# Fixed issue order for the first block: re-sequenced start-up work and per-block manual scheduling in a fused time-mix and GELU FFN kernel

A Trainium2 kernel in Tile, reviewed for correctness before it was run.

## The reference

~~~python
import numpy as np
import jax
import jax.numpy as jnp
def _softmax(x, axis=-1):
    return jax.nn.softmax(x, axis=axis)
def _gelu(x):
    return jax.nn.gelu(x, approximate=True)
def _silu(x):
    return jax.nn.silu(x)
def _sigmoid(x):
    return jax.nn.sigmoid(x)
def _layernorm(x, axis=-1, eps=1e-05):
    m = jnp.mean(x, axis=axis, keepdims=True)
    v = jnp.var(x, axis=axis, keepdims=True)
    return (x - m) / jnp.sqrt(v + eps)
def _scatter_add(tgt, idx, src, axis=0):
    return tgt.at[idx].add(src)
def _segment_sum(src, seg, n):
    return jax.ops.segment_sum(src, seg, n)
kernel_name = 'mk_prb_d1_jaxref_r4_ecfbfb'
def setup_inputs(seed: int=0):
    np.random.seed(seed)
    _w = jnp.asarray
    def _L0_attn_setup():
        import jax, jax.numpy as jnp
        import numpy as np
        DIM = 512
        HIDDEN = 704
        EPS = 1e-05
        key = jax.random.key(seed)
        ks = jax.random.split(key, 8)
        B, T = (4, 512)
        x = jax.random.normal(ks[0], (B, T, DIM), dtype=jnp.float32)
        Wk = jax.random.normal(ks[1], (HIDDEN, DIM), dtype=jnp.float32) / np.sqrt(DIM)
        Wr = jax.random.normal(ks[2], (HIDDEN, DIM), dtype=jnp.float32) / np.sqrt(DIM)
        Wv = jax.random.normal(ks[3], (DIM, HIDDEN), dtype=jnp.float32) / np.sqrt(HIDDEN)
        time_mix_k = jnp.ones((DIM,), dtype=jnp.float32)
        time_mix_r = jnp.ones((DIM,), dtype=jnp.float32)
        time_decay = jax.random.uniform(ks[4], (HIDDEN,), dtype=jnp.float32, minval=-0.1, maxval=-0.01)
        ln_gamma = jnp.ones((DIM,), dtype=jnp.float32)
        ln_beta = jnp.zeros((DIM,), dtype=jnp.float32)
        return {'x': x, 'time_mix_k': time_mix_k, 'time_mix_r': time_mix_r, 'Wk': Wk, 'Wr': Wr, 'Wv': Wv, 'time_decay': time_decay, 'ln_gamma': ln_gamma, 'ln_beta': ln_beta}
    _L0_attn_in = _L0_attn_setup()
    def _L0_ffn_setup():
        import jax, jax.numpy as jnp
        import numpy as np
        key = jax.random.key(seed)
        k1, k2, k3, k4, k5 = jax.random.split(key, 5)
        B, L, H, N = (2, 512, 512, 2048)
        x = jax.random.normal(k1, (B, L, H), dtype=jnp.float32)
        W0 = jax.random.normal(k2, (N, H), dtype=jnp.float32) * (1.0 / np.sqrt(H))
        bias0 = jax.random.normal(k3, (N,), dtype=jnp.float32) * 0.02
        W1 = jax.random.normal(k4, (H, N), dtype=jnp.float32) * (1.0 / np.sqrt(N))
        bias1 = jax.random.normal(k5, (H,), dtype=jnp.float32) * 0.02
        return {'x': x, 'W0': W0, 'bias0': bias0, 'W1': W1, 'bias1': bias1}
    _L0_ffn_in = _L0_ffn_setup()
    _d = {'L0_attn_x': _L0_attn_in['x'], 'L0_attn_time_mix_k': _L0_attn_in['time_mix_k'], 'L0_attn_time_mix_r': _L0_attn_in['time_mix_r'], 'L0_attn_Wk': _L0_attn_in['Wk'], 'L0_attn_Wr': _L0_attn_in['Wr'], 'L0_attn_Wv': _L0_attn_in['Wv'], 'L0_attn_time_decay': _L0_attn_in['time_decay'], 'L0_attn_ln_gamma': _L0_attn_in['ln_gamma'], 'L0_attn_ln_beta': _L0_attn_in['ln_beta'], 'L0_ffn_W0': _L0_ffn_in['W0'], 'L0_ffn_bias0': _L0_ffn_in['bias0'], 'L0_ffn_W1': _L0_ffn_in['W1'], 'L0_ffn_bias1': _L0_ffn_in['bias1']}
    _x0 = _d['L0_attn_x']
    _d['L0_attn_x'] = jax.random.normal(jax.random.fold_in(jax.random.key(seed), 1), (4, 1024, 512), dtype=_x0.dtype)
    del _x0
    return _d
def reference(L0_attn_x, L0_attn_time_mix_k, L0_attn_time_mix_r, L0_attn_Wk, L0_attn_Wr, L0_attn_Wv, L0_attn_time_decay, L0_attn_ln_gamma, L0_attn_ln_beta, L0_ffn_W0, L0_ffn_bias0, L0_ffn_W1, L0_ffn_bias1):
    def _L0_attn_ref(x, time_mix_k, time_mix_r, Wk, Wr, Wv, time_decay, ln_gamma, ln_beta):
        import jax, jax.numpy as jnp
        import numpy as np
        DIM = 512
        HIDDEN = 704
        EPS = 1e-05
        xx = jnp.concatenate([x[:, 1:2, :], x[:, :-1, :]], axis=1) - x
        k = jnp.einsum('btc,hc->bth', x + xx * time_mix_k, Wk)
        r = jnp.einsum('btc,hc->bth', x + xx * time_mix_r, Wr)
        w = jnp.exp(-jnp.exp(time_decay))
        def step(state, kr):
            k_t, r_t = kr
            state = state * w + jax.nn.relu(k_t)
            return (state, state * r_t)
        B = x.shape[0]
        init = jnp.zeros((B, HIDDEN), dtype=x.dtype)
        _, out = jax.lax.scan(step, init, (jnp.swapaxes(k, 0, 1), jnp.swapaxes(r, 0, 1)))
        out = jnp.swapaxes(out, 0, 1)
        out = jnp.einsum('bth,ch->btc', out, Wv)
        mu = jnp.mean(out, axis=-1, keepdims=True)
        var = jnp.var(out, axis=-1, keepdims=True)
        out = (out - mu) * jax.lax.rsqrt(var + EPS) * ln_gamma + ln_beta
        return out
    def _L0_ffn_ref(x, W0, bias0, W1, bias1):
        import jax, jax.numpy as jnp
        import numpy as np
        B, L, H = x.shape
        X = x.reshape(-1, H).astype(jnp.float16)
        D = jnp.dot(X.astype(jnp.float32), W0.T) + bias0
        D = jax.nn.gelu(D, approximate=False).astype(jnp.float16)
        E = jnp.dot(D.astype(jnp.float32), W1.T) + bias1
        return E.astype(jnp.float16).reshape(B, L, H)
    x = L0_attn_x
    xn = _layernorm(x, axis=-1)
    x = x + _L0_attn_ref(xn, L0_attn_time_mix_k, L0_attn_time_mix_r, L0_attn_Wk, L0_attn_Wr, L0_attn_Wv, L0_attn_time_decay, L0_attn_ln_gamma, L0_attn_ln_beta) + _L0_ffn_ref(xn, L0_ffn_W0, L0_ffn_bias0, L0_ffn_W1, L0_ffn_bias1)
    return x
~~~

## The kernel before

This version passed the check below.

~~~python
from collections import defaultdict
from contextlib import ExitStack
from functools import partial
import concourse.bass as bass
import concourse.tile as tile
from concourse import mybir
from concourse.masks import make_identity
from concourse._compat import with_exitstack
F16 = mybir.dt.float16
F32 = mybir.dt.float32
F32R = mybir.dt.float32r
I32 = mybir.dt.int32
AF = mybir.ActivationFunctionType
ALU = mybir.AluOpType
P = 128
EPS = 1e-5
@with_exitstack
def time_mix_and_gelu_ffn(
    ctx: ExitStack,
    tc: tile.TileContext,
    x: bass.AP,
    mix_k: bass.AP,
    mix_r: bass.AP,
    wkT: bass.AP,
    wrT: bass.AP,
    wvT: bass.AP,
    decay: bass.AP,
    gamma: bass.AP,
    beta: bass.AP,
    w0T: bass.AP,
    bias0: bass.AP,
    w1T: bass.AP,
    bias1: bass.AP,
    out: bass.AP,
):
    nc = tc.nc
    B, T, C = x.shape
    HID = wkT.shape[1]
    N = w0T.shape[1]
    TB = 512
    NS = TB // P
    NC = C // P
    NN = N // P
    Q = 32
    S = 4096.0
    MASK = -4096
    NF = HID // P
    H0 = NF * P
    HF = P // 2
    assert HID - H0 == HF and TB == C
    blocks = [(b, t) for b in range(B) for t in range(0, T, TB)]
    LAST = len(blocks) - 1
    def pool(name, bufs, **kw):
        return ctx.enter_context(tc.tile_pool(name=name, bufs=bufs, **kw))
    wide = pool("wide", 1)
    const = pool("const", 1)
    ps_mm = pool("ps_mm", 4, space=bass.MemoryType.PSUM)
    ps_e = pool("ps_e", 4, space=bass.MemoryType.PSUM)
    dram = pool("dram", 1, space=bass.MemoryType.DRAM)
    def part(name, dtype=F32R, tag="q", bufs=48):
        return wide.tile([P, TB], dtype, tag=tag, name=name, bufs=bufs)
    def temp(name):
        return const.tile([P, TB], F32, tag="s", name=name, bufs=5)
    def small(shape, tag, name, bufs=2):
        return const.tile(shape, F32, tag=tag, name=name, bufs=bufs)
    def bank(name):
        return ps_mm.tile([P, TB], F32, tag="mm", name=name)
    def tokens_of(i, s):
        b, t0 = blocks[i]
        return b, slice(t0 + s * P, t0 + (s + 1) * P)
    def load_x(i, name, amid=lambda: None):
        xs = const.tile([P, NS, C], F32, tag="x", name=f"{name}_{i}")
        for s in range(NS):
            if s == NS // 2:
                amid()
            b, rows = tokens_of(i, s)
            nc.sync.dma_start(xs[:, s, :], x[b, rows, :])
        return xs
    FIRST = 3
    sources = (wkT, wrT)
    raw_w = {}
    def load_raw(kind, h):
        w = part(f"w{'kr'[kind]}_{h}", F32)
        raw_w[kind, h] = w.rearrange("p (c k) -> p c k", c=NC)
        src = sources[kind].rearrange("(c p) k -> p c k", p=P)
        nc.sync.dma_start(raw_w[kind, h], src[:, :, h * P : (h + 1) * P])
    x_now = load_x(0, "x", lambda: [load_raw(0, h) for h in range(FIRST)])
    ident = part("ident", F32)[:, :P]
    make_identity(nc, ident)
    nhalf = const.tile([P, NS], F32, name="nhalf")
    nc.vector.memset(nhalf, -0.5)
    eps_sb = const.tile([P, 1], F32, name="eps_sb")
    nc.vector.memset(eps_sb, EPS)
    mix_rows = part("mix_rows", F32)[: 2 * NC, :P]
    mix_sb = const.tile([P, 2 * NC], F32, name="mix_sb")
    rest_sb = const.tile([P, 2 * NC], F32, name="rest_sb")
    mk_sb, mr_sb = mix_sb[:, :NC], mix_sb[:, NC:]
    ND = NF + 1
    late_rows = part("late_rows", F32)[: ND + NN, :P]
    nc.vector.memset(late_rows[:, HF:], 0.0)
    late_sb = const.tile([P, ND + NN], F32, name="late_sb")
    w_sb, b0_sb = late_sb[:, :ND], late_sb[:, ND:]
    def rows_of(ap):
        return ap.rearrange("(c p) -> c p", p=P)
    nc.scalar.dma_start(mix_rows[:NC], rows_of(mix_k))
    nc.scalar.dma_start(mix_rows[NC:], rows_of(mix_r))
    nc.scalar.dma_start(late_rows[:NF], rows_of(decay[:H0]))
    nc.scalar.dma_start(late_rows[NF:ND, :HF], decay[H0:].rearrange("(c p) -> c p", p=HF))
    nc.scalar.dma_start(late_rows[ND:], rows_of(bias0))
    for h in range(FIRST, NF):
        load_raw(0, h)
    for h in range(NF):
        load_raw(1, h)
    raw_half = part("raw_half", F32).rearrange("p (two c k) -> p two c k", two=2, c=NC)
    for kind, src in enumerate(sources):
        nc.sync.dma_start(
            raw_half[:, kind], src.rearrange("(c p) k -> p c k", p=P)[:, :, H0:]
        )
    wv_sb = const.tile([P, NF + 1, C], F32, name="wv_sb")
    gamma_sb = const.tile([P, C], F32, name="gamma_sb")
    beta_sb = const.tile([P, C], F32, name="beta_sb")
    b1_sb = const.tile([P, C], F32, name="b1_sb")
    def load_late_constants():
        for h in range(NF):
            nc.sync.dma_start(wv_sb[:, h, :], wvT[h * P : (h + 1) * P, :])
        for half in range(2):
            nc.sync.dma_start(wv_sb[half * HF : (half + 1) * HF, NF, :], wvT[H0:, :])
        nc.sync.dma_start(gamma_sb, gamma.partition_broadcast(P))
        nc.sync.dma_start(beta_sb, beta.partition_broadcast(P))
        nc.sync.dma_start(b1_sb, bias1.partition_broadcast(P))
    def split(hi, lo, raw):
        nc.scalar.copy(hi, raw)
        nc.vector.tensor_sub(lo, raw, hi.bitcast(F32))
    G = TB // P
    w0 = {}
    w0_raw = {}
    def load_w0(g, c, **home):
        w0_raw[c, g] = raw = part(f"w0raw_{g}_{c}", F32, **home)
        nc.sync.dma_start(raw, w0T[c * P : (c + 1) * P, g * TB : (g + 1) * TB])
    def split_w0(g, c):
        w0[c, g] = part(f"w0h_{c}_{g}"), part(f"w0l_{c}_{g}")
        split(*w0[c, g], w0_raw.pop((c, g)))
    w1_dram = [dram.tile([P, 2, C], F32R, name=f"w1d_{n}") for n in range(NN)]
    w1_raw = {}
    stores = []
    def store_weights():
        while stores:
            nc.sync.dma_start(*stores.pop(0))
    def load_w1_raw(n):
        w1_raw[n] = part(f"w1raw_{n}", F32)
        nc.sync.dma_start(w1_raw[n], w1T[n * P : (n + 1) * P, :])
    def load_w1(i, n):
        if i == LAST and n >= NN - 2:
            parts = [part(f"w1_{i}_{n}_{p}") for p in range(2)]
            for p in range(2):
                nc.sync.dma_start(parts[p].bitcast(F32), w1_dram[n][:, p, :].bitcast(F32))
            return parts
        w1 = wide.tile([P, 2, C], F32R, tag="w1", name=f"w1_{i}_{n}", bufs=2)
        if i == 0:
            split(w1[:, 0, :], w1[:, 1, :], w1_raw.pop(n))
            stores.append((w1_dram[n].bitcast(F32), w1.bitcast(F32)))
        else:
            nc.sync.dma_start(w1.bitcast(F32), w1_dram[n].bitcast(F32))
        return [w1[:, p, :] for p in range(2)]
    kr_dram = {
        (kind, h): [dram.tile([P, TB], F32R, name=f"krd_{kind}_{h}_{p}") for p in range(3)]
        for kind in range(2)
        for h in range(NF)
    }
    half_w = [part(f"half_w_{kind}", tag="half", bufs=2) for kind in range(2)]
    half_w = [w.rearrange("p (c two k) -> p c two k", c=NC, two=2) for w in half_w]
    def truncated(raw, name):
        u = temp(name)
        nc.vector.tensor_scalar(u.bitcast(I32), raw.bitcast(I32), MASK, None, ALU.bitwise_and)
        return u
    def split_kr(kind, h):
        raw = raw_w.pop((kind, h)).rearrange("p c k -> p (c k)")
        name = f"{kind}_{h}"
        u = truncated(raw, f"wu_{name}")
        d = temp(f"wd_{name}")
        nc.vector.tensor_sub(d, raw, u)
        terms = [part(f"wt_{name}_{p}", tag="kr", bufs=6) for p in range(3)]
        nc.scalar.copy(terms[0], u)
        nc.scalar.activation(terms[1], d, AF.Copy, scale=S)
        nc.vector.scalar_tensor_tensor(terms[2], d, -S, u, ALU.mult, ALU.add)
        for p in range(3):
            stores.append((kr_dram[kind, h][p].bitcast(F32), terms[p].bitcast(F32)))
    def split_half():
        u = truncated(raw_half.rearrange("p two c k -> p (two c k)"), "half_u")
        u = u.rearrange("p (two c k) -> p two c k", two=2, c=NC)
        for kind in range(2):
            nc.scalar.copy(half_w[kind][:, :, 0, :], u[:, kind])
            nc.vector.tensor_sub(half_w[kind][:, :, 1, :], raw_half[:, kind], u[:, kind])
    def load_kr(j, kind, h):
        terms = [part(f"kr_{j}_{kind}_{h}_{p}", tag="kr", bufs=6) for p in range(3)]
        for p in range(3):
            nc.sync.dma_start(terms[p].bitcast(F32), kr_dram[kind, h][p].bitcast(F32))
        return [t.rearrange("p (c k) -> p c k", c=NC) for t in terms]
    def split_x(raw, name):
        u = truncated(raw, f"u{name}")
        h, l, m = (part(f"{p}{name}") for p in "hlm")
        nc.scalar.copy(h, u)
        nc.vector.tensor_sub(l, raw, u)
        nc.vector.scalar_tensor_tensor(m, l.bitcast(F32), -S, u, ALU.mult, ALU.add)
        return h, l, m
    xnT = const.tile([P, NC, TB + 1], F32, name="xnT")
    last = const.tile([P, NC, 1], F32, name="last")
    carry = const.tile([P, NF + 1], F32, name="carry")
    def rstd_of(var, name):
        n = var.shape[1]
        r = small([P, n], f"rstd{n}", name)
        nc.gpsimd.tensor_scalar_add(r, var, EPS)
        nc.gpsimd.tensor_tensor(r, r, nhalf[:, :n], ALU.pow)
        return r
    def stats_of(mv, s, src, name):
        st6 = small([P, 6], "st6", name)
        nc.vector.bn_stats(st6, src)
        nc.vector.bn_aggr(mv[:, s, :], st6)
    def normalize(dst, src, mean, rstd):
        nc.vector.tensor_scalar(dst, src, mean, rstd, ALU.subtract, ALU.mult)
    norm = {}
    def norm_stats(i, xs):
        mv = small([P, NS, 2], "mv", f"mvx_{i}")
        for s in range(NS):
            stats_of(mv, s, xs[:, s, :], f"stx_{i}_{s}")
        norm[i] = mv, rstd_of(mv[:, :, 1], f"rx_{i}")
    def norm_apply(i, xs):
        mv, rstd = norm.pop(i)
        for s in range(NS):
            normalize(xs[:, s, :], xs[:, s, :], mv[:, s, 0:1], rstd[:, s : s + 1])
    def transposed(xn, first=0, end=(P // Q) ** 2):
        src = xn.rearrange("p s (c i a) -> p s c i a", c=NC, a=Q)
        dst = xnT[:, :, 1:].rearrange("p c (s j b) -> p s c j b", s=NS, b=Q)
        for k in range(first, end):
            j, i = divmod(k, P // Q)
            nc.vector.transpose(
                dst[i * Q : (i + 1) * Q, :, :, j, :],
                src[j * Q : (j + 1) * Q, :, :, i, :],
            )
    x16s, xks, xrs = {}, {}, {}
    def mixed(i, c):
        t0 = blocks[i][1]
        now = xnT[:, c, 1:]
        if t0 > 0:
            nc.gpsimd.tensor_copy(xnT[:, c, 0:1], last[:, c, :])
        else:
            nc.vector.tensor_copy(xnT[:, c, 0:1], now[:, 0:2][:, 1:2])
        x16s[i, c] = const.tile([P, TB], F16, tag="x16", name=f"x16_{i}_{c}", bufs=4)
        nc.scalar.copy(x16s[i, c], now)
        if t0 + TB < T:
            nc.gpsimd.tensor_copy(last[:, c, :], xnT[:, c, TB : TB + 1])
        xx = temp(f"xx_{i}_{c}")
        nc.vector.tensor_sub(xx, xnT[:, c, :TB], now)
        if i == 1:
            dsts = part(f"xk_{i}_{c}", F32), part(f"xr_{i}_{c}", F32)
        else:
            dsts = temp(f"xk_{i}_{c}"), now
        for dst, m in zip(dsts, (mk_sb, mr_sb)):
            nc.vector.scalar_tensor_tensor(
                dst, xx, m[:, c : c + 1], now, ALU.mult, ALU.add
            )
        xks[i, c] = dsts[0] if i == 1 else split_x(dsts[0], f"k_{i}_{c}")
        xrs[i, c] = dsts[1]
    def split_xr(i, c):
        xrs[i, c] = split_x(xrs[i, c], f"r_{i}_{c}")
    def ffn_input(i):
        xf = [part(f"xf_{i}_{c}", tag="xf", bufs=4) for c in range(NC)]
        for c in range(NC):
            nc.scalar.copy(xf[c], x16s.pop((i, c)))
        return xf
    def product(dst, w, src, c):
        return nc.tensor.matmul(dst, w[:, c, :], src, start=(c == 0), stop=(c == NC - 1))
    def first_inputs(xs, behind):
        pts = [ps_e.tile([P, TB], F32, tag="pe", name=f"pt_0_{c}") for c in range(NC)]
        idle = bank("idle")
        tiny = bank("small")
        mix_t, late_t = tiny[:, : 2 * NC], tiny[:, 2 * NC : 2 * NC + ND + NN]
        mv = small([P, NS, 2], "mv", "mvx_0")
        dev = small([P, NS], f"rstd{NS}", "rx_0")
        rstds = {}
        for c in range(NC):
            xks[0, c] = part(f"xk_0_{c}", F32)
            xrs[0, c] = part(f"xr_0_{c}", F32)
        zeros = nc.const_aps.tensor(0.0, (P, P), F32)
        def busy(n):
            for _ in range(n):
                nc.tensor.matmul(idle[:, :P], zeros, zeros, start=True, stop=True)
        def stats(s):
            stats_of(mv, s, xs[:, s, :], f"stx_0_{s}")
            rstds[s] = rstd_of(mv[:, s, 1:], f"rx_0_{s}")
        def first_stats():
            sixes = [small([P, 6], "st6", f"stx_0_{s}") for s in range(2)]
            rstds[0] = dev[:, :1]
            nc.vector.bn_stats(sixes[0], xs[:, 0, :])
            nc.vector.bn_aggr(mv[:, 0, :], sixes[0])
            nc.scalar.activation(rstds[0], mv[:, 0, 1:], AF.Sqrt, bias=eps_sb)
            nc.vector.bn_stats(sixes[1], xs[:, 1, :])
            nc.vector.reciprocal(rstds[0], rstds[0])
            normalized(0, slice(0, P))
            normalized(0, slice(P, C))
            nc.vector.bn_aggr(mv[:, 1, :], sixes[1])
            rstds[1] = rstd_of(mv[:, 1, 1:], "rx_0_1")
        def normalized(s, cols=slice(0, C)):
            normalize(xs[:, s, cols], xs[:, s, cols], mv[:, s, 0:1], rstds[s])
        def turned(s):
            for c in range(NC):
                nc.tensor.transpose(
                    pts[c][:, s * P : (s + 1) * P], xs[:, s, c * P : (c + 1) * P], ident
                )
        def mixed_first(kind, c, a, b):
            src = pts[c]
            dst = (xks, xrs)[kind][0, c]
            scaled_x = dst if kind == 0 else temp(f"ar_0_{c}")
            j = kind * NC + c
            m = mix_sb[:, j : j + 1]
            scaled = nc.scalar.activation(
                scaled_x[:, a:b], src[:, a:b], AF.Identity, scale=rest_sb[:, j : j + 1]
            )
            def add(a, b, before):
                return nc.vector.scalar_tensor_tensor(
                    dst[:, a:b], src[:, before], m, scaled_x[:, a:b], ALU.mult, ALU.add
                )
            if a == 0:
                add(0, 1, slice(1, 2))
                a = 1
            return scaled, add(a, b, slice(a - 1, b - 1))
        def products(c, cols):
            for h, pk in enumerate(pks):
                product(pk[:, cols], raw_w[0, h], xks[0, c][:, cols], c)
        with tc.manual_schedule(
            engines={nc.scalar.engine, nc.vector.engine, nc.tensor.engine}
        ):
            nc.scalar.activation(dev[:, 1:2], eps_sb, AF.Sqrt)
            busy(10)
            nc.tensor.transpose(mix_t, mix_rows, ident[: 2 * NC, : 2 * NC])
            first_stats()
            nc.scalar.copy(mix_sb, mix_t)
            nc.scalar.activation(rest_sb, mix_t, AF.Identity, bias=1.0, scale=-1.0)
            turned(0)
            nc.tensor.transpose(late_t, late_rows, ident[: ND + NN, : ND + NN])
            busy(1)
            pks = [bank(f"pk_0_{h}") for h in range(FIRST)]
            for s in range(NS):
                cols = slice(s * P, (s + 1) * P)
                for c in range(NC):
                    if c == NC // 2 and s + 1 < NS:
                        normalized(s + 1)
                    mixed_first(0, c, cols.start, cols.stop)
                for c in range(NC):
                    if c == NC - 1 and s + 1 < NS:
                        turned(s + 1)
                    products(c, cols)
                if s == 0:
                    nc.scalar.copy(late_sb, late_t)
                    nc.scalar.activation(w_sb, w_sb, AF.Exp)
                    nc.scalar.activation(w_sb, w_sb, AF.Exp, scale=-1.0)
                if s + 2 < NS:
                    stats(s + 2)
            for c in range(NC):
                scaled, added = mixed_first(1, c, 0, TB)
        behind.enter_context(tc.issue_after(scaled.ins))
        behind.enter_context(tc.issue_after(added.ins))
        def first_x16s():
            for c, pt in enumerate(pts):
                x16s[0, c] = const.tile([P, TB], F16, tag="x16", name=f"x16_0_{c}", bufs=4)
                nc.scalar.copy(x16s[0, c], pt)
                nc.scalar.copy(last[:, c, :], pt[:, TB - 1 :])
        return first_x16s, pks
    gs, ghs, ks = {}, {}, {}
    def scanned(j, h, hw, dst, src):
        t0 = blocks[j][1]
        nc.vector.tensor_tensor_scan(
            dst[:hw],
            w_sb[:hw, h : h + 1].to_broadcast([hw, TB]),
            src[:hw],
            0.0 if t0 == 0 else carry[:hw, h : h + 1],
            ALU.mult,
            ALU.add,
        )
        if t0 + TB < T:
            nc.gpsimd.tensor_copy(carry[:hw, h : h + 1], dst[:hw, TB - 1 : TB])
    def state_tile(j, h):
        gs[j, h] = const.tile([P, TB], F32, tag="g", name=f"g_{j}_{h}", bufs=NF)
        return gs[j, h]
    def gated_half(j, st, r):
        def tokens(ap, odd):
            return ap.rearrange("p (s two t) -> p s two t", two=2, t=P)[:, :, odd, :]
        ghs[j] = const.tile([P, NS // 2, P], F32, tag="gh", name=f"gh_{j}")
        for odd in range(2):
            nc.vector.tensor_mul(
                ghs[j][odd * HF : (odd + 1) * HF], tokens(st[:HF], odd), tokens(r, odd)
            )
    def raw_k(j, h, pk=None):
        if pk is None:
            pk = bank(f"pk_{j}_{h}")
            for c in range(NC):
                product(pk, raw_w[0, h], xks[j, c], c)
        def after():
            rk = temp(f"rk_{j}_{h}")
            nc.scalar.activation(rk, pk, AF.Relu)
            scanned(j, h, P, state_tile(j, h), rk)
        return after
    def raw_r(j, h):
        pr = bank(f"pr_{j}_{h}")
        for c in range(NC):
            state["pr"] = product(pr, raw_w[1, h], xrs[j, c], c)
        def after():
            nc.vector.tensor_mul(gs[j, h], gs[j, h], pr)
        return after
    def raw_halves(j, sums):
        for c in range(NC):
            for q, sum_ in enumerate(sums):
                rows = slice(q * HF, (q + 1) * HF)
                for out_, kind, src in (
                    (sum_[:HF], 0, xks[j, c]),
                    (sum_[HF:], 1, xrs[j, c]),
                ):
                    nc.tensor.matmul(
                        out_,
                        raw_half[rows, kind, c, :],
                        src[rows],
                        start=(c == 0),
                        stop=(c == NC - 1),
                    )
        def after():
            both = temp(f"kr_{j}")
            nc.scalar.copy(both, sums[0])
            nc.vector.tensor_add(both, both, sums[1])
            rk, st = temp(f"rk_{j}_{NF}"), temp(f"st_{j}_{NF}")
            nc.scalar.activation(rk[:HF], both[:HF], AF.Relu)
            scanned(j, NF, HF, st, rk)
            gated_half(j, st, both[HF:])
        return after
    def three_pass(j, kind, h):
        xs = xks if kind == 0 else xrs
        w = ks.pop((j, kind, h))
        pa, pb = bank(f"pa_{j}_{kind}_{h}"), bank(f"pb_{j}_{kind}_{h}")
        for c in range(NC):
            for p in range(2):
                nc.tensor.matmul(
                    pa,
                    w[p][:, c, :],
                    xs[j, c][p],
                    start=(c == 0 and p == 0),
                    stop=(c == NC - 1 and p == 1),
                )
        for c in range(NC):
            product(pb, w[2], xs[j, c][2], c)
        def after():
            a, y = temp(f"a_{j}_{kind}_{h}"), temp(f"y_{j}_{kind}_{h}")
            nc.scalar.activation(a, pa, AF.Copy, scale=1.0 + 1.0 / S)
            nc.vector.scalar_tensor_tensor(y, pb, -1.0 / S, a, ALU.mult, ALU.add)
            if kind == 0:
                nc.scalar.activation(y, y, AF.Relu)
                scanned(j, h, P, state_tile(j, h), y)
            else:
                nc.vector.tensor_mul(gs[j, h], gs[j, h], y)
        return after
    def half_pass(j, kind):
        xs = xks if kind == 0 else xrs
        w = half_w[kind]
        pa = bank(f"ph_{j}_{kind}")
        for c in range(NC):
            for p in range(2):
                nc.tensor.matmul(
                    pa,
                    w[:, c].rearrange("p two k -> p (two k)"),
                    xs[j, c][p],
                    start=(c == 0 and p == 0),
                    stop=(c == NC - 1 and p == 1),
                )
        def after():
            a, y = temp(f"a_{j}_{kind}_{NF}"), temp(f"y_{j}_{kind}_{NF}")
            nc.scalar.copy(a[:HF], pa[HF:])
            nc.vector.tensor_add(y[:HF], pa[:HF], a[:HF])
            if kind == 0:
                nc.scalar.activation(y[:HF], y[:HF], AF.Relu)
                ks[j] = temp(f"st_{j}_{NF}")
                scanned(j, NF, HF, ks[j], y)
            else:
                gated_half(j, ks.pop(j), y[:HF])
        return after
    pos, zs, xres = {}, {}, {}
    def out_full(i, s):
        pos[s] = bank(f"po_{i}_{s}")
        for h in range(NF):
            nc.tensor.matmul(
                pos[s],
                gs[i, h][:, s * P : (s + 1) * P],
                wv_sb[:, h, :],
                start=(h == 0),
                stop=False,
            )
    def out_halves(i, pair):
        for s in pair:
            rows = slice(s % 2 * HF, (s % 2 + 1) * HF)
            for t in range(0, P, HF):
                nc.tensor.matmul(
                    pos[s][t : t + HF],
                    ghs[i][rows, s // 2, t : t + HF],
                    wv_sb[rows, NF, :],
                    start=False,
                    stop=True,
                )
    def residual(i, s):
        po = pos.pop(s)
        mv = small([P, 1, 2], "mv1", f"mvy_{i}_{s}", 4)
        stats_of(mv, 0, po, f"sty_{i}_{s}")
        rstd = rstd_of(mv[:, :, 1], f"ry_{i}_{s}")
        z = const.tile([P, C], F32, tag="z", name=f"z_{i}_{s}", bufs=NS)
        nc.vector.scalar_tensor_tensor(
            z, po, mv[:, 0, 0:1], gamma_sb, ALU.subtract, ALU.mult
        )
        zs[i, s] = z
        def rest():
            nc.vector.scalar_tensor_tensor(z, z, rstd, beta_sb, ALU.mult, ALU.add)
            nc.vector.tensor_add(z, z, xres[i][:, s, :])
        return rest
    def out_piece(i, s):
        out_full(i, s)
        if s % 2 == 0:
            return lambda: None
        pair = (s - 1, s)
        out_halves(i, pair)
        def after():
            rests = [residual(i, s) for s in pair]
            for rest in rests:
                rest()
        return after
    def rounded(i, s, sum_, cols=slice(0, C), base=None):
        e16 = const.tile([P, C], F16, tag="e16", name=f"e16_{i}_{s}_{cols.start}", bufs=4)
        e16 = e16[:, : cols.stop - cols.start]
        nc.vector.tensor_add(e16, sum_, (b1_sb if base is None else base)[:, cols])
        return e16
    def finish(i, s, e16, cols=slice(0, C), stores=1):
        z = zs[i, s]
        b, rows = tokens_of(i, s)
        nc.vector.tensor_add(z[:, cols], z[:, cols], e16)
        width = (cols.stop - cols.start) // stores
        for c0 in range(cols.start, cols.stop, width):
            cut = slice(c0, c0 + width)
            nc.sync.dma_start(out[b, rows, cut], z[:, cut])
    def up(i, n):
        pd = bank(f"pd_{i}_{n}")
        g, k = divmod(n, G)
        for c in range(NC):
            for p in range(2):
                nc.tensor.matmul(
                    pd,
                    w0[c, g][p][:, k * P : (k + 1) * P],
                    xf[c],
                    start=(c == 0 and p == 0),
                    stop=(c == NC - 1 and p == 1),
                )
        def after():
            d16 = const.tile([P, TB], F16, tag="d16", name=f"d16_{i}_{n}")
            nc.scalar.activation(d16, pd, AF.Gelu, bias=b0_sb[:, n : n + 1])
            if i == LAST and n >= NN - 2:
                d = part(f"d_{i}_{n}")
            else:
                d = part(f"d_{i}_{n}", tag="d", bufs=3)
            nc.scalar.copy(d, d16)
            return d
        return after
    def down(n, s, d, w1, first=0, end=NN, sum_=None, cols=slice(0, C)):
        for p in range(2):
            nc.tensor.matmul(
                pe[s] if sum_ is None else sum_,
                d[:, s * P : (s + 1) * P],
                w1[p][:, cols],
                start=(n == first and p == 0),
                stop=(n == end - 1 and p == 1),
            )
    def end_by_columns(s, chunks, base):
        first = NN - len(chunks)
        for half in range(2):
            cols = slice(half * C // 2, (half + 1) * C // 2)
            sum_ = bank(f"end_{s}_{half}")[:, : C // 2]
            for n, operands in chunks:
                down(n, s, *operands, first=first, sum_=sum_, cols=cols)
            finish(LAST, s, rounded(LAST, s, sum_, cols, base), cols)
    AHEAD = 2
    state = {}
    behind = ExitStack()
    first_x16s, pks = first_inputs(x_now, behind)
    for h in range(NF):
        raw_k(0, h, pks[h] if h < FIRST else None)()
        raw_r(0, h)()
    first_x16s()
    xf = ffn_input(0)
    with tc.issue_after(state["pr"].ins):
        sums = [ps_e.tile([P, TB], F32, tag="pe", name=f"pkr_0_{q}") for q in range(2)]
        raw_halves(0, sums)()
    for g in range(2):
        for c in range(NC):
            load_w0(g, c)
            split_w0(g, c)
    for n in range(AHEAD):
        load_w1_raw(n)
    load_late_constants()
    x_now = load_x(1, "x")
    waiting = [(up(0, n)(), load_w1(0, n)) for n in range(AHEAD)]
    norm_stats(1, x_now)
    norm_apply(1, x_now)
    transposed(x_now)
    for c in range(NC):
        load_w0(2, c)
        split_w0(2, c)
    behind.close()
    for n in range(AHEAD, AHEAD + 2):
        load_w1_raw(n)
    followers = []
    e16s = []
    with tc.manual_schedule(engines={nc.tensor.engine, nc.sync.engine}):
        for i in range(len(blocks)):
            j, j2 = i + 1, i + 2
            tail = 4 if i == LAST else 0
            by_columns = range(NS // 2, NS) if tail else ()
            pieces, bg, pre = {}, defaultdict(list), defaultdict(list)
            def put(n, fn, *args):
                bg[n].append(lambda: fn(*args))
            if i == 0:
                def first_res():
                    xres[0] = load_x(0, "xres")
                put(0, first_res)
            for s in range(NS):
                pieces[s] = [out_piece, i, s]
            if j <= LAST:
                if i == 0:
                    order = [(0, h) for h in range(NF)] + [(1, h) for h in range(NF)]
                    for k, (kind, h) in enumerate(order):
                        pieces[4 + k + kind] = [(raw_k, raw_r)[kind], j, h]
                        put(5 + k, split_kr, kind, h)
                    pieces[9] = [
                        lambda j: raw_halves(j, [bank(f"pkr_{j}_{q}") for q in range(2)]), j
                    ]
                    put(13, split_half)
                    for c in range(NC):
                        put(c, mixed, j, c)
                        put(4 + c, partial(load_w0, tag="kr", bufs=6), 3, c)
                        put(6 + c, split_w0, 3, c)
                else:
                    order = [(0, h) for h in range(NF)] + [(1, h) for h in range(NF)]
                    for k, (kind, h) in enumerate(order):
                        pieces[4 + k + 2 * kind] = [three_pass, j, kind, h]
                        def fetch(kind, h):
                            ks[j, kind, h] = load_kr(j, kind, h)
                        put((2, 3)[k] if k < 2 else 2 + k + 2 * (k > 6), fetch, kind, h)
                    pieces[9] = [half_pass, j, 0]
                    pieces[10] = [half_pass, j, 1]
                    for c in range(1, NC):
                        put(c - 1, mixed, j, c)
                    put(4, split_xr, j, 0)
                    put(8, split_xr, j, 1)
                    put(9, split_xr, j, 2)
                    put(9, split_xr, j, 3)
            if j2 <= LAST:
                def fetch_x():
                    state["x"] = load_x(j2, "x")
                put(5, fetch_x)
                put(6, lambda: norm_stats(j2, state["x"]))
                put(7, lambda: norm_apply(j2, state["x"]))
                for n, ks_ in enumerate((0, 5, 10, 16)[:-1]):
                    end = (5, 10, 16)[n]
                    put((8 if i == 0 else 10) + n, lambda a, b: transposed(state["x"], a, b), ks_, end)
                put(13, mixed, j2, 0)
            if j <= LAST:
                def fetch_res():
                    xres[j] = load_x(j, "xres")
                put(14, fetch_res)
            pe = [ps_e.tile([P, C], F32, tag="pe", name=f"pe_{i}_{s}") for s in range(NS)]
            for n in range(NN):
                ahead = n + AHEAD
                if ahead == NN and j <= LAST:
                    xf = ffn_input(j)
                nxt = (i, ahead) if ahead < NN else (j, ahead - NN)
                gelu = up(*nxt) if nxt[0] <= LAST else None
                for follow in followers:
                    follow()
                followers = []
                if gelu:
                    d = gelu()
                if n == 0:
                    for s, e16 in enumerate(e16s):
                        finish(i - 1, s, e16)
                    e16s = []
                if n < NN - tail:
                    operands = waiting.pop(0)
                    for s in range(NS):
                        down(n, s, *operands, end=NN - tail if s in by_columns else NN)
                if gelu:
                    waiting.append((d, load_w1(*nxt)))
                if n in pieces:
                    fn, *args = pieces[n]
                    followers.append(fn(*args))
                if i == 0 and n + 4 < NN:
                    load_w1_raw(n + 4)
                for fn in bg[n]:
                    fn()
                store_weights()
            if not tail:
                e16s = [rounded(i, s, pe[s]) for s in range(NS)]
    with tc.manual_schedule(engines={nc.tensor.engine, nc.vector.engine}):
        chunks = list(zip(range(NN - tail, NN), waiting))
        bases = {}
        for s in by_columns:
            bases[s] = temp(f"base_{s}")
            nc.vector.tensor_add(bases[s], pe[s], b1_sb)
        for s in range(NS):
            if s in by_columns:
                end_by_columns(s, chunks, bases[s])
            else:
                for n, operands in chunks:
                    down(n, s, *operands)
                finish(LAST, s, rounded(LAST, s, pe[s]), stores=2)
_TRANSPOSED = {"L0_attn_Wk", "L0_attn_Wr", "L0_attn_Wv", "L0_ffn_W0", "L0_ffn_W1"}
_INS = [
    "L0_attn_x",
    "L0_attn_time_mix_k",
    "L0_attn_time_mix_r",
    "L0_attn_Wk",
    "L0_attn_Wr",
    "L0_attn_Wv",
    "L0_attn_time_decay",
    "L0_attn_ln_gamma",
    "L0_attn_ln_beta",
    "L0_ffn_W0",
    "L0_ffn_bias0",
    "L0_ffn_W1",
    "L0_ffn_bias1",
]
def kernel(**inputs):
    import numpy as np
    import concourse.bacc as bacc
    from concourse.bass_utils import run_bass_kernel_spmd
    nc = bacc.Bacc("TRN2", target_bir_lowering=False, num_devices=1)
    arrays, args = {}, []
    for name in _INS:
        a = np.asarray(inputs[name])
        a = np.ascontiguousarray(a.T if name in _TRANSPOSED else a)
        arrays[f"in_{name}"] = a
        args.append(
            nc.dram_tensor(
                f"in_{name}", a.shape, mybir.dt.from_np(a.dtype), kind="ExternalInput"
            ).ap()
        )
    shape = inputs["L0_attn_x"].shape
    args.append(nc.dram_tensor("out", shape, F32, kind="ExternalOutput").ap())
    with tile.TileContext(nc) as tc:
        time_mix_and_gelu_ffn(tc, *args)
    r = run_bass_kernel_spmd(nc, [arrays], core_ids=[0])
    return r.results[0]["out"]
~~~

## The change

The change removes the scheduler's freedom over the start of the kernel. Weight and input loads are issued early. The splitting of FFN weights and the normalisation and transposition of block 1 are then placed by hand between the first block's matmul groups, with TensorE, VectorE, ScalarE and SyncE all in written order. Block 0 of the main loop runs under the same four-engine order, and later blocks keep the TensorE and SyncE order, now in one scheduling section per block. Some loop steps move to suit the fixed order: the w1 split goes after the background work, the raw w1 prefetch becomes one trip shorter, and block 2's first mix moves to trip 14.

~~~diff
--- before.py
+++ after.py
@@ -218,13 +218,15 @@
         nc.vector.bn_aggr(mv[:, s, :], st6)
     def normalize(dst, src, mean, rstd):
         nc.vector.tensor_scalar(dst, src, mean, rstd, ALU.subtract, ALU.mult)
     norm = {}
-    def norm_stats(i, xs):
-        mv = small([P, NS, 2], "mv", f"mvx_{i}")
-        for s in range(NS):
-            stats_of(mv, s, xs[:, s, :], f"stx_{i}_{s}")
-        norm[i] = mv, rstd_of(mv[:, :, 1], f"rx_{i}")
+    def norm_stats(i, xs, *ss):
+        if 0 in ss:
+            norm[i] = small([P, NS, 2], "mv", f"mvx_{i}")
+        for s in ss:
+            stats_of(norm[i], s, xs[:, s, :], f"stx_{i}_{s}")
+        if NS - 1 in ss:
+            norm[i] = norm[i], rstd_of(norm[i][:, :, 1], f"rx_{i}")
     def norm_apply(i, xs):
         mv, rstd = norm.pop(i)
         for s in range(NS):
             normalize(xs[:, s, :], xs[:, s, :], mv[:, s, 0:1], rstd[:, s : s + 1])
@@ -582,38 +584,61 @@
     AHEAD = 2
     state = {}
     behind = ExitStack()
     first_x16s, pks = first_inputs(x_now, behind)
-    for h in range(NF):
-        raw_k(0, h, pks[h] if h < FIRST else None)()
-        raw_r(0, h)()
-    first_x16s()
-    xf = ffn_input(0)
-    with tc.issue_after(state["pr"].ins):
-        sums = [ps_e.tile([P, TB], F32, tag="pe", name=f"pkr_0_{q}") for q in range(2)]
-        raw_halves(0, sums)()
     for g in range(2):
         for c in range(NC):
             load_w0(g, c)
-            split_w0(g, c)
+    x_now = load_x(1, "x")
     for n in range(AHEAD):
         load_w1_raw(n)
     load_late_constants()
-    x_now = load_x(1, "x")
-    waiting = [(up(0, n)(), load_w1(0, n)) for n in range(AHEAD)]
-    norm_stats(1, x_now)
-    norm_apply(1, x_now)
-    transposed(x_now)
     for c in range(NC):
         load_w0(2, c)
-        split_w0(2, c)
+    load_w1_raw(AHEAD)
+    engines = {e.engine for e in (nc.tensor, nc.vector, nc.scalar, nc.sync)}
+    with tc.manual_schedule(engines=engines):
+        for h in range(FIRST):
+            raw_k(0, h, pks[h])()
+        first_x16s()
+        xf = ffn_input(0)
+        def split_w0s(g, *cs):
+            for c in cs:
+                split_w0(g, c)
+        def stats_1(*ss):
+            for s in ss:
+                norm_stats(1, x_now, s)
+        between = iter(
+            (
+                lambda: split_w0s(0, 0, 1),
+                lambda: (split_w0s(0, 2, 3), stats_1(0)),
+                lambda: stats_1(1, 2, 3),
+                lambda: split_w0s(1, 0, 1),
+                lambda: norm_apply(1, x_now),
+                lambda: (split_w0s(1, 2, 3), transposed(x_now, 0, 2)),
+                lambda: transposed(x_now, 2, 6),
+            )
+        )
+        for h in range(FIRST):
+            raw_r(0, h)()
+            next(between)()
+        for h in range(FIRST, NF):
+            for piece in (raw_k, raw_r):
+                piece(0, h)()
+                next(between)()
+        sums = [ps_e.tile([P, TB], F32, tag="pe", name=f"pkr_0_{q}") for q in range(2)]
+        follow = raw_halves(0, sums)
+        ups = [up(0, n) for n in range(AHEAD)]
+        w1s = [load_w1(0, n) for n in range(AHEAD)]
+        follow()
+        waiting = [(gelu(), w1) for gelu, w1 in zip(ups, w1s)]
     behind.close()
-    for n in range(AHEAD, AHEAD + 2):
-        load_w1_raw(n)
     followers = []
     e16s = []
-    with tc.manual_schedule(engines={nc.tensor.engine, nc.sync.engine}):
-        for i in range(len(blocks)):
+    for i in range(len(blocks)):
+        with tc.manual_schedule(
+            engines=engines if i == 0 else {nc.tensor.engine, nc.sync.engine}
+        ):
             j, j2 = i + 1, i + 2
             tail = 4 if i == LAST else 0
             by_columns = range(NS // 2, NS) if tail else ()
             pieces, bg, pre = {}, defaultdict(list), defaultdict(list)
@@ -621,8 +646,11 @@
                 bg[n].append(lambda: fn(*args))
             if i == 0:
                 def first_res():
                     xres[0] = load_x(0, "xres")
+                put(0, lambda: transposed(x_now, 6))
+                put(0, lambda: (split_w0(2, 0), split_w0(2, 1)))
+                put(1, lambda: (split_w0(2, 2), split_w0(2, 3)))
                 put(0, first_res)
             for s in range(NS):
                 pieces[s] = [out_piece, i, s]
             if j <= LAST:
@@ -657,14 +685,14 @@
             if j2 <= LAST:
                 def fetch_x():
                     state["x"] = load_x(j2, "x")
                 put(5, fetch_x)
-                put(6, lambda: norm_stats(j2, state["x"]))
+                put(6, lambda: norm_stats(j2, state["x"], *range(NS)))
                 put(7, lambda: norm_apply(j2, state["x"]))
                 for n, ks_ in enumerate((0, 5, 10, 16)[:-1]):
                     end = (5, 10, 16)[n]
                     put((8 if i == 0 else 10) + n, lambda a, b: transposed(state["x"], a, b), ks_, end)
-                put(13, mixed, j2, 0)
+                put(14 if i == 0 else 13, mixed, j2, 0)
             if j <= LAST:
                 def fetch_res():
                     xres[j] = load_x(j, "xres")
                 put(14, fetch_res)
@@ -687,17 +715,19 @@
                 if n < NN - tail:
                     operands = waiting.pop(0)
                     for s in range(NS):
                         down(n, s, *operands, end=NN - tail if s in by_columns else NN)
-                if gelu:
+                if gelu and i > 0:
                     waiting.append((d, load_w1(*nxt)))
                 if n in pieces:
                     fn, *args = pieces[n]
                     followers.append(fn(*args))
-                if i == 0 and n + 4 < NN:
-                    load_w1_raw(n + 4)
+                if i == 0 and ahead + 1 < NN:
+                    load_w1_raw(ahead + 1)
                 for fn in bg[n]:
                     fn()
+                if i == 0:
+                    waiting.append((d, load_w1(*nxt)))
                 store_weights()
             if not tail:
                 e16s = [rounded(i, s, pe[s]) for s in range(NS)]
     with tc.manual_schedule(engines={nc.tensor.engine, nc.vector.engine}):
~~~

## The check

The check is the build for the chip, then a run in the instruction-level simulator with its race detector on. The run must end, and the outputs must be finite and agree with the reference within bounds. The ways it can end:

A. it passes
B. a data race: two accesses to the same memory (SBUF, PSUM or DRAM) that nothing orders, a PSUM bank conflict among them
C. a semaphore race: a wait that different increments can meet, or an increment or clear that is not ordered with a wait and can change what the wait sees
D. deadlock or hang: instructions wait on each other for ever, whether the build finds the cycle, the simulator stops, or the run times out
E. NaN or inf turns up in an output or on the way
F. wrong values: finite, but they differ from the reference by more than the check allows
G. a read of memory that was never written or still holds another tile's data, or an access out of bounds
H. the build refuses the kernel: no space, an operand or instruction that the hardware rules do not allow, or a check of the builder such as low-precision accumulation
I. the chip stops the program with an error

## The review, before the run

The arithmetic is unchanged and Tile still derives every semaphore. The main risk is a cycle between slot reuse and the newly fixed VectorE and ScalarE order. If every slot's last use is written before its reuse, written order is itself a valid schedule. So the work is to count each tag and find exceptions.

**Tag `q` (48 slots).**
- The early loads reach 14 + 8 (`xk_0`, `xr_0`) + 8 (w0 g=0,1) + 2 + 4 + 1 = 37, with no release needed.
- `ident`, `mix_rows` and `late_rows` then go (34). The eight splits net +1 each, peaking at 43.
- `raw_halves(0)` frees 8 and the two w1 splits free 2, so the loop starts at 32.
- Trips 0 to 3 end at 36, 40, 42 and 44. Trips 5 to 8 peak at 45, 45, 46 and 47.
- Trip 9 would touch 48, but `raw_halves(1)` is written before that trip's background work and frees the four `xk_1` tiles. It fits.

**Tag `w1` (2 slots), the least trusted place.** In trip 0, `load_w1(0, 2)` is written before `store_weights()`, yet it needs the slot of `w1_0_0`, whose store to DRAM is still in `stores`.
- SyncE's trip 0 order is `load_w1_raw(3)`, the four `xres_0` loads, then the store of `w1_0_0`.
- `xres_0` needs the single `x` slot, freed by `transposed(x_now, 6)` on VectorE.
- With `load_w1` in its old position, ahead of `bg[n]`, VectorE would wait on a store queued behind a load that waits on VectorE.
- The new `if i == 0: waiting.append((d, load_w1(*nxt)))` follows `for fn in bg[n]`, so the transposes come first and no cycle forms.
- For n ≥ 1 the store of `w1_0_n` is written in an earlier trip than the split that reuses its slot.

**Tag `x16` (4 slots).** `mixed(2, 0)` needs a slot that `ffn_input(1)` frees on ScalarE in trip 14. At trip 13 a fixed ScalarE would block itself. `put(14 if i == 0 else 13, ...)` puts it after `ffn_input`.

**Tag `kr` (6 slots).** Trip 6 runs `split_kr`, `split_w0(3,0)`, then `load_w0(3,2)`. Two raws plus three terms are live, and the previous terms' stores were written in trip 5. It fits.

**PSUM.** The `mm` tag reaches at most three live banks in the block 0 loop, for example `po_0`, `po_1` and `pd_4` in trip 2. The `pe` tag goes `pts`, then `sums` after `first_x16s()`, then `pe_0_s` after `follow()`. Each release is written first.

**Smaller tags.**
- `d` holds three tiles and has three slots.
- `xf_1` is written after `up(0,15)` in trip 13.
- `g`, `gh`, `z`, `e16`, `s` and `mv` turn over in written order.

**Prefetch.** Raw w1 chunk n+2 is popped in trip n. Chunk 2 is loaded before the loop, and `load_w1_raw(ahead + 1)` in trip n loads n+3, up to chunk 15 in trip 12. Every pop finds its entry.

**w0 groups.** Group 2 is split in trips 0 and 1 and first used in trip 6. Group 3 is split in trips 6 to 9 and first used in trip 10.

**Python paths.**
- `between` has seven entries for 3 + 4 calls.
- `norm_stats(1, x_now, s)` allocates at s=0 and adds `rstd` at s=3. The `*range(NS)` call does both.
- `transposed` covers 0–2, 2–6 and 6–16, all before `mixed(1, 0)`.

**One section per block.** Splitting the section only removes ordering edges on TensorE and SyncE. Data dependencies remain, including those on the DRAM copies of w1. The next block's SyncE chain starts with `finish`, which needs the previous block's sums.

**VectorE operands in different quadrants.** `gated_half` multiplies `st[:HF]` by `both[HF:]`, as before. Tile adds the needed wait, and a manual schedule is not a critical section.

**Numerics and initialisation.** The operations, dtypes and rounding are the same. `last` and `carry` are written before block 1 reads them.

Chances: A 83%, B 3%, C 1%, D 7%, E 1%, F 2%, G 1%, H 2%, I 0%.
Forecast: A

## The result

The version passed the check. It also gave the right result on a Trainium2 chip.

## An earlier try

An earlier version of this change deadlocked:

~~~text
DeadlockException: Deadlock detected!
Tile x16_2_0_1414 (needed by I-1415, InstTensorCopy from kernel.py::251) is waiting for a slot of tag 'x16' of pool 'const' (bufs=4); all of that tag's slots are held by x16_1_0_670, x16_1_1_726, x16_1_2_790, x16_1_3_836.
If the tiles on a line above must be live at the same time, raise bufs= for their tag or give some of them another tag.
  line 780, in kernel: with tile.TileContext(nc) as tc:
~~~

From that version to this one:

~~~diff
--- before.py
+++ after.py
@@ -594,8 +594,7 @@
     load_late_constants()
     for c in range(NC):
         load_w0(2, c)
-    for n in range(AHEAD, AHEAD + 2):
-        load_w1_raw(n)
+    load_w1_raw(AHEAD)
     engines = {e.engine for e in (nc.tensor, nc.vector, nc.scalar, nc.sync)}
     with tc.manual_schedule(engines=engines):
         for h in range(FIRST):
@@ -692,7 +691,7 @@
                 for n, ks_ in enumerate((0, 5, 10, 16)[:-1]):
                     end = (5, 10, 16)[n]
                     put((8 if i == 0 else 10) + n, lambda a, b: transposed(state["x"], a, b), ks_, end)
-                put(13, mixed, j2, 0)
+                put(14 if i == 0 else 13, mixed, j2, 0)
             if j <= LAST:
                 def fetch_res():
                     xres[j] = load_x(j, "xres")
@@ -722,8 +721,8 @@
                 if n in pieces:
                     fn, *args = pieces[n]
                     followers.append(fn(*args))
-                if i == 0 and n + 4 < NN:
-                    load_w1_raw(n + 4)
+                if i == 0 and ahead + 1 < NN:
+                    load_w1_raw(ahead + 1)
                 for fn in bg[n]:
                     fn()
                 if i == 0:
~~~

## Why

The change puts the start-up work after `first_inputs` under a fixed order on all four engines, where no manual schedule stood before, and adds VectorE and ScalarE to the engines whose order is fixed in block 0. Tile still orders the data accesses. The new danger is slot reuse: an engine held in written order cannot run a later instruction that would free the slot an earlier one is waiting for. A place fails if some use of the tile that holds the slot cannot finish without an instruction written after the waiter on the waiter's own engine.

**Tag `x16`, settled by a run.** It has four slots.
- The holders are `x16_1_0` to `x16_1_3`. `put(c, mixed, j, c)` writes them in trips 0 to 3 of block 0.
- Their last reader is `nc.scalar.copy(xf[c], x16s.pop((i, c)))` in `ffn_input(1)`. It runs when `ahead == NN`, which with `AHEAD = 2` and `NN` = 16 is the top of trip 14.
- The waiter is `x16_2_0`, first written by `nc.scalar.copy(x16s[i, c], now)` in `mixed(2, 0)`. In the earlier try this sat in trip 13.
- The waiter therefore stood ahead of the freeing copies on ScalarE, whose order was fixed. The build reported `x16_2_0_1414` waiting on exactly those four tiles.
- `put(14 if i == 0 else 13, mixed, j2, 0)` puts the waiter in trip 14's background work, after `ffn_input`.
- Later blocks may keep trip 13, because their fixed set is only TensorE and SyncE. The version before used trip 13 in every block under that set and passed.

**Tag `w1`, two slots; shown only by the code.** In trip 0 `load_w1(0, 2)` needs the slot of `w1_0_0`, and that tile's store is written later, in `store_weights()`.
- On SyncE the store comes behind `load_w1_raw(3)` and the `xres_0` loads.
- `xres_0` needs the single `x` slot. `transposed(x_now, 6)` frees it on VectorE.
- With `waiting.append((d, load_w1(*nxt)))` after `for fn in bg[n]`, those transposes precede the split, so SyncE can reach the store.
- With the call in its former place, the split would stand before the transposes on VectorE, and the store would wait behind them: a cycle. That variant was not run; the earlier try already had the new place.

**Tag `q`, 48 slots.** By count block 0's loop starts at 32 tiles and peaks at 47 in trip 8. In trip 9 `raw_halves(1)` is written before the background work and is the last reader of the four `xk_1` tiles.

**PSUM.** `pts` is last read in `first_x16s()`, which precedes `sums`. `sums` is evacuated in `follow()`, which precedes the first `down`. Each bank's release is written before its reuse.

**Values.** No operation, dtype or rounding changed. Trip n loads raw chunk n+3 and splits chunk n+2, and chunk 2 is loaded before the loop, so every `w1_raw.pop(n)` finds its entry. Group 2 of w0 is split in trips 0 and 1, while `up(0, 8)` first needs it in trip 6.

**What is not settled.** The step from the earlier try changed two things: the trip of `mixed(2, 0)` and the depth of the raw w1 prefetch. The report names only `x16`. One more raw tile would bring the counted peak of `q` to 48, which still fits, so nothing shown says the shorter prefetch was needed. The two were not run apart. Splitting the schedule into one section per block was not run on its own either.

## On a chip

`gated_half` multiplies `st[:HF]` by `both[HF:]`, two SBUF inputs that start in different quadrants; the Trainium skill ("VectorE: DVE Perf Modes") says such an instruction can hang together with a later unguarded VectorE one. Nothing shown says that the simulator models this hang. The chip run reported here gave the right result, which answers it for this version as run.

## The review in hindsight

The forecast was right. The step that decided it was to treat written order as the schedule and look for tags whose release is written after the reuse. On `x16` it said: "At trip 13 a fixed ScalarE would block itself", and the earlier try failed in just that way. On `w1` it followed the chain from the split through the store and the `xres_0` loads to the transposes, and found the line that breaks the cycle.

One step was right but went without its ground. "Tile adds the needed wait, and a manual schedule is not a critical section" was stated without a line to show it; Tile does make the later VectorE instructions that can hang with such a one wait for it outside critical sections, and the code opens none. The version before never ran `gated_half` with VectorE in the fixed set, so its pass did not cover this either. The runs bear the forecast out, but they do not show by what means the wait is added.

## What to carry to other kernels

When more engines are put into a fixed issue order, recount every tile tag: for each reuse, find the last use on each engine of the tile that holds the slot, and check that none is written after the waiter on the waiter's own engine. A placement that passed while an engine could be reordered may deadlock once that engine is fixed, as `x16` did at trip 13. Follow the wait across engines too, through a store queued behind a load that itself waits for a slot.
